# A change to a kernel

A Trainium2 kernel in raw Bass. Each change is traced through the code before it is run; then its result is given, and at the end why.

## The inputs

From the reference program:

~~~python
kernel_name = 'mk_adaln_d1_jaxref_r8_807a4a'
~~~

The reference program's inputs, by name, type and shape:

~~~text
L0_attn_x: float32 [16, 256, 128]
L0_attn_W_Q: float32 [128, 128]
L0_attn_W_K: float32 [128, 128]
L0_attn_W_V: float32 [128, 128]
L0_attn_W_O: float32 [128, 128]
L0_ffn_ln_w: float32 [128]
L0_ffn_Wg: float32 [128, 8]
L0_ffn_bg: float32 [8]
L0_ffn_W1a: float32 [8, 128, 512]
L0_ffn_b1a: float32 [8, 512]
L0_ffn_W1b: float32 [8, 128, 512]
L0_ffn_b1b: float32 [8, 512]
L0_ffn_W2: float32 [8, 512, 128]
L0_ffn_b2: float32 [8, 128]
L0_c: float32 [16, 128]
L0_wmod: float32 [128, 768]
~~~

## The kernel

This version passes the check below. Parts that the changes do not touch are left out, as marked.

~~~python
from contextlib import ExitStack
import numpy as np
import concourse.bass as bass
from concourse import mybir
F32 = mybir.dt.float32
F16 = mybir.dt.float16
BF16 = mybir.dt.bfloat16
I32 = mybir.dt.int32
U32 = mybir.dt.uint32
ALU = mybir.AluOpType
ACT = mybir.ActivationFunctionType
AX = mybir.AxisListType
P = 128
B, S, D = 16, 256, 128
H, DK = 16, 8
E, K, F = 8, 2, 512
NS = S // P
HG = 4
SLOT = P // HG
FB = F // P
TS = 256
NT = (B * S * K + E * (TS - 1)) // TS
REGION = B * S + TS
ROWS = E * REGION + TS
ROWW = D + 4
W_IDX, W_WGT = D, D + 1
NOUT = B * S * K
CHUNK = F // NS
SM_SCALE = float(1.0 / np.sqrt(np.float32(DK)))
EPS_LN = 1e-5
EPS_RMS = float(np.finfo(np.float32).eps)
MASKED = -1e30
C_COS, C_SIN, C_E, C_BASE, C_TOK, C_POW, C_J = 0, 8, 16, 24, 32, 36, 40
NC32 = C_J + NT + 1
class Steps:
    def __init__(self, sem, names):
        self.sem, self.names = sem, names.split()
    def after(self, n, name):
        return times(n, len(self.names), self.names.index(name) + 1)
def times(n, k, c=0):
    m, r, unroll = n
    return m * (unroll * k) + (r * k + c)
def plus(n, by):
    m, r, unroll = n
    return m + (r + by) // unroll, (r + by) % unroll, unroll
def due(count):
    return not isinstance(count, int) or count > 0
def build(nc, x_in, wq, wk, wv, wo, ln_w, wg, bg, w1a, b1a, w1b, b1b, w2, b2, c_in, wmod, const32,
          const16, constb, dummy_in, out):
    ctx = ExitStack()
    with ctx:
        def sb(name, shape, dt=F32):
            return ctx.enter_context(nc.sbuf_tensor(name, shape, dt))
        def sem(name):
            return ctx.enter_context(nc.semaphore(name))
        def steps(name, names):
            return Steps(sem(name), names)
        mod_rows = nc.dram_tensor("mod_rows", [B, 4 * D], F32).ap()
        rows = nc.dram_tensor("expert_rows", [ROWS, ROWW], F32).ap()
        outs = nc.dram_tensor("expert_outs", [NOUT, D], F32).ap()
# ... lines 61 to 73 left out
        shift_in = sb("shift_in", [P, B])
        w_hi = sb("w_hi", [P, 4, D], F16)
        w_lo = sb("w_lo", [P, 4, D], F16)
        wg_sb = sb("wg_sb", [P, E])
# ... lines 78 to 87 left out
        st0 = sb("st0", [P, NS, 6])
        mv0 = sb("mv0", [P, NS, 2])
        ve0 = sb("ve0", [P, NS])
        rstd0 = sb("rstd0", [P, NS])
        xhat0 = sb("xhat0", [P, NS, D])
        ht32 = sb("ht32", [P, S])
# ... lines 94 to 99 left out
        qk_tok = sb("qk_tok", [P, 2, NS, 2 * H, SLOT], F16)
        qk_t = sb("qk_t", [P, 2, 2 * HG, S], F16)
        k_pad = sb("k_pad", [P, 2, H, S], F16)
        nmax = sb("nmax", [P, H, 3])
        q_max = sb("q_max", [P, 2, HG, S], F16)
        v_aug = sb("v_aug", [P, 2, NS, H, SLOT])
        probs = sb("probs", [P, 4, S + P])
        o_t = sb("o_t", [P, 2, HG, S])
        mod_b = sb("mod_b", [P, 2, 4 * D])
        rsum = sb("rsum", [P, NS, H])
# ... lines 110 to 152 left out
        silu_a = sb("silu_a", [P, FB, TS])
        h32 = sb("h32", [P, FB, TS])
        hh = sb("hh", [P, 2, FB, TS], F16)
        hl = sb("hl", [P, 2, FB, TS], F16)
        yb = sb("yb", [P, 2, NS, D])
        y_sb = sb("y_sb", [P, 4, NS, D])
        gb_sb = k_pad[:, 0].rearrange("p h t -> p (h t)").bitcast(F32).rearrange("p (b d) -> p b d", d=D)
        free = we_lo[:].rearrange("p n f -> p (n f)").bitcast(F32)
        def last(start, blocks):
            return free[:, start * NS * D:(start + blocks) * NS * D]
        y_in = last(0, 8).rearrange("p (r s k d) -> p r s k d", s=NS, k=K, d=D)
        ysum = last(8, 4).rearrange("p (r s d) -> p r s d", s=NS, d=D)
        ygate = last(12, 4).rearrange("p (r s d) -> p r s d", s=NS, d=D)
        res = last(16, 4).rearrange("p (r s d) -> p r s d", s=NS, d=D)
        banks = [ctx.enter_context(nc.psum_tensor(f"bank{i}", [P, 512], F32)) for i in range(8)]
        row_bank, col_bank = banks[0:2], banks[2:4]
        o_bank, chain_a, chain_b, tail_bank = banks[4:8]
        chain_a16, chain_b16 = chain_a[:].bitcast(F16), chain_b[:].bitcast(F16)
        c_in_sem, w_in_sem, wmod_in_sem, consts_in = sem("c_in"), sem("w_in"), sem("wmod_in"), sem("consts_in")
        b1_in_sem, dummy_in_sem = sem("b1_in"), sem("dummy_in")
        x_in0, x_in1 = sem("x_in0"), sem("x_in1")
        moe_consts_in = sem("moe_consts_in")
        dummies_out = sem("dummies_out")
        mod_out, gb_in = sem("mod_out"), sem("gb_in")
        init_vec, init_pool = sem("init_vec"), sem("init_pool")
        setup_pe = steps("setup_pe", "c_t w_t mod_t b1_t")
        setup_act = steps("setup_act", "silu w_hi b1")
        setup_vec = steps("setup_vec", "scale shift copied w_lo abs_a abs_b sign_a sign_b sgn_a sgn_b gate_a gate_b plus1")
        wstage_in = [sem("wstage_in0"), sem("wstage_in1")]
        mod_in = [sem("mod_in0"), sem("mod_in1")]
        pad_in = [[[sem(f"pad_in{h}{p}{g}") for g in range(HG)] for p in range(2)] for h in range(2)]
        pe0 = steps("pe0", "x_t proj0 proj1 t0 t1")
        vecn = steps("vecn", "stats0 stats1 aggr0 aggr1 var xhat0 xhat1")
        pooln = steps("pooln", "rstd")
        vec0 = steps("vec0", "cos0 sin0a sin0b cos1 sin1a sin1b hi0 hi1")
        act0 = steps("act0", "h32 h_hi v0 v1 khi0 khi1 ev0 ev1 w_hi")
        pool0 = steps("pool0", "h_lo zero_m turn0 turn1 qlo0 klo0 qlo1 klo1 w_lo")
        rows_ready, max_ready = sem("rows_ready"), sem("max_ready")
        vec1 = steps("vec1", "m0a m1a m0b m1b")
        pe1 = steps("pe1", "ta tb")
        act1 = steps("act1", "v_aug eva evb")
        cols_ready, probs_ready, probs_used, group_saved = sem("cols_ready"), sem("probs_ready"), sem("probs_used"), sem("group_saved")
        pe3a = steps("pe3a", "o0 o1 on_t wo")
        vec3a = steps("vec3a", "rs0 on0 rs1 on1 on_lo gated")
        act3a = steps("act3a", "on_hi")
        pool3a = steps("pool3a", "resid")
        pe3b = steps("pe3b", "xn_t logits")
        vec3b = steps("vec3b", "stats0 stats1 aggr0 aggr1 var xhat0 xhat1 ms xn0 xn1 logits max0 max1 idx0 idx1 idxf chosen member gap")
        act3b = steps("act3b", "sq0 sq1 xn_t xn_hi egap")
        act_place = steps("act_place", "copy")
        pool3b = steps("pool3b", "rstd scaled shifted rms xn_lo")
        pe_rank = steps("pe_rank", "ranks")
        vec_place = steps("vec_place", "rank filled den w1 at w2 pos_f pos_i tok tok_on")
        sent = [sem("sent0"), sem("sent1")]
        table = sem("table")
        padded = sem("padded")
        g_arrived = [sem(f"g_arrived{r}") for r in range(4)]
        named = steps("named", "number weight")
        pe_x = sem("pe_x")
        act_x = sem("act_x")
        pe_ab, act_silu, vec_h, act_hh, vec_hl = sem("pe_ab"), sem("act_silu"), sem("vec_h"), sem("act_hh"), sem("vec_hl")
        pe_y, vec_y, act_y = sem("pe_y"), sem("vec_y"), sem("act_y")
        y_sent = [sem(f"y_sent{r}") for r in range(4)]
        y_back = [sem(f"y_back{r}") for r in range(4)]
        pool_sum, vec_gate, vec_res = sem("pool_sum"), sem("vec_gate"), sem("vec_res")
        out_done = [sem(f"out_done{r}") for r in range(4)]
        TABLE_STEPS = 18
        N_CONST = 3
        N_MOE_CONST = 4
        def number(n):
            return n // 2, n % 2, 2
        def pipeline(eng, iteration):
            def one(i):
                iteration(number(i), *(0 <= i + n < B for n in (-3, -2, -1, 0, 1, 2, 3)))
            for i in range(-3, 5):
                one(i)
            with eng.Fori(2, (B - 3) // 2) as m:
                iteration((m, 1, 2), *[True] * 7)
                iteration((m + 1, 0, 2), *[True] * 7)
            for i in range(B - 3, B + 3):
                one(i)
        def is_first(i, n):
            return isinstance(i[0], int) and times(i, 1) == n
        def tile_number(n):
            return n // 4, n % 4, 4
        def experts_of(eng):
            regs = [eng.alloc_register(f"expert{r}") for r in range(4)]
            before = [eng.alloc_register(f"expert_before{r}") for r in range(2)]
            def read(j):
                m, r, _ = j
                if r == 0:
                    for n in range(2):
                        eng.reg_mov(before[n], regs[2 + n] if due(times(j, 1)) else 0)
                    eng.load(regs, tile_e[0:1, bass.ds(4 * m, 4)])
                known = before + regs
                return [eng.snap(known[2 + r - n], min_val=0, max_val=E - 1) for n in range(3)]
            return read
        def pad_experts(eng, first):
            ends = [eng.alloc_register(f"end{n}") for n in range(4)]
            eng.load(ends, tab_i[0:1, 0, first:first + 4])
            for end in ends:
                v = eng.snap(end, min_val=0, max_val=ROWS - TS)
                eng.dma_start(rows[bass.ds(v, TS), :].rearrange("(s p) w -> p s w", p=P), dummy_sb[:]).then_inc(padded, 16)
        def in_fours(eng, first, end, body):
            start = max(4, (first + 3) // 4 * 4)
            for n in range(first, start):
                body((n // 4, n % 4, 4))
            eights = (end - start) // 8
            with eng.Fori(0, eights) as q:
                for r in range(8):
                    body((2 * q + (start // 4 + r // 4), r % 4, 4))
            for n in range(start + 8 * eights, end):
                body((n // 4, n % 4, 4))
# ... lines 266 to 271 left out
        def _(sp):
# ... lines 273 to 281 left out
            sp.dma_start(b2_sb[:], b2.unsqueeze(0).broadcast_to([P, E, D])).then_inc(moe_consts_in, 16)
            for n, b1 in enumerate((b1a, b1b)):
                sp.dma_start(b1_rows[:, n, :], b1.rearrange("e (c f) -> (e c) f", f=P)).then_inc(b1_in_sem, 16)
            sp.dma_start(dummy_sb[:], dummy_in.rearrange("(s p) w -> p s w", p=P)).then_inc(dummy_in_sem, 16)
            sp.wait_ge(init_pool, 2)
            def iteration(i, placing, routing, closing, s2, s1, s0, norm):
                if is_first(i, -1):
                    sp.wait_ge(setup_vec.sem, len(setup_vec.names))
                    sp.dma_start(mod_rows, mod_sb[:]).then_inc(mod_out, 16)
                    sp.wait_ge(dummy_in_sem, 16)
                    sp.dma_start(rows[E * REGION:, :].rearrange("(s p) w -> p s w", p=P), dummy_sb[:]).then_inc(dummies_out, 16)
                if is_first(i, 0):
                    sp.wait_ge(mod_out, 16)
                if s0:
                    b = plus(i, 2)
                    m, par, _ = b
                    if due(pool0.after(plus(b, -2), "w_lo")):
                        sp.wait_ge(pool0.sem, pool0.after(plus(b, -2), "w_lo"))
                    sp.dma_start(wstage[:, par, 0, :], w1a_v[m, par]).then_inc(wstage_in[par], 16)
                    sp.dma_start(wstage[:, par, 1, :], w1b_v[m, par]).then_inc(wstage_in[par], 16)
                    sp.dma_start(wstage[:, par, 2, :].rearrange("p (c d) -> p c d", d=D), w2_v[m, par]).then_inc(wstage_in[par], 16)
                if s2:
                    m, par, _ = i
                    if due(pool3b.after(plus(i, -2), "shifted")):
                        sp.wait_ge(pool3b.sem, pool3b.after(plus(i, -2), "shifted"))
                    sp.dma_start(mod_b[:, par, :], mod_rows[bass.ds(times(i, 1), 1), :].broadcast_to([P, 4 * D])).then_inc(mod_in[par], 16)
                if s0:
                    b = plus(i, 2)
                    par = b[1]
                    sp.wait_ge(act0.sem, act0.after(b, "ev1"))
                    for half in range(2):
                        if due(times(plus(b, -2), H, 8 * (half + 1))):
                            sp.wait_ge(cols_ready, times(plus(b, -2), H, 8 * (half + 1)))
                        for g in range(HG):
                            at = slice(SLOT * g, SLOT * g + SLOT)
                            heads = k_pad[at, par, :, :].rearrange("p (j g) t -> p j g t", g=HG)[:, 2 * half:2 * half + 2, g, :]
                            sp.dma_start(heads, qk_t[at, par, HG + 2 * half:HG + 2 * half + 2, :]).then_inc(pad_in[half][par][g], 16)
            pipeline(sp, iteration)
            sp.wait_ge(cols_ready, B * H)
            sp.dma_start(gb_sb, mod_rows[:, 3 * D:].unsqueeze(0).broadcast_to([P, B, D])).then_inc(gb_in, 16)
            sp.wait_ge(table, 1)
            pad_experts(sp, 0)
            sp.wait_ge(padded, 16 * E)
            sp.wait_ge(sent[0], 64 * B // 2)
            sp.wait_ge(sent[1], 64 * B // 2)
            sp.wait_ge(dummies_out, 16)
            sp.wait_ge(table, TABLE_STEPS)
            def load(j):
                r = j[1]
                if due(times(plus(j, -4), 1, 1)):
                    sp.wait_ge(pe_x, times(plus(j, -4), 1, 1))
                    sp.nop(nofuse=True)
                    sp.wait_ge(named.sem, named.after(plus(j, -4), "weight"))
                    sp.nop(nofuse=True)
                v = sp.value_load(tile_row[0:1, bass.ds(times(j, 1), 1)], min_val=0, max_val=ROWS - TS)
                sp.dma_start(g_in[:, r, :, :], rows[bass.ds(v, TS), :].rearrange("(s p) w -> p s w", p=P)).then_inc(g_arrived[r], 16)
            in_fours(sp, 0, NT, load)
            for r in range(4):
                sp.wait_ge(y_sent[r], 32 * ((NT - r + 3) // 4))
            back = outs.rearrange("(b s p k) d -> b p s k d", s=NS, p=P, k=K)
            def finish(n):
                m, r, _ = n
                if due(times(plus(n, -4), 1, 1)):
                    sp.wait_ge(pool_sum, times(plus(n, -4), 1, 1))
                sp.dma_start(y_in[:, r], back[times(n, 1)]).then_inc(y_back[r], 16)
            in_fours(sp, 0, B, finish)
            for r in range(4):
                sp.wait_ge(out_done[r], 16 * (B // 4))
        @block.gpsimd
        def _(pool):
            for par in range(2):
                nc.gpsimd.memset(k_pad[:, par].rearrange("p h t -> p (h t)").bitcast(F32), 0.0).then_inc(init_pool, 1)
            nc.gpsimd.memset(v_aug[:], 0.0).then_inc(init_pool, 1)
            pool.wait_ge(init_pool, 3)
            nc.gpsimd.memset(v_aug[:, :, :, :, DK:DK + 1], 1.0).then_inc(init_pool, 1)
            nc.gpsimd.memset(send[:], 0.0).then_inc(init_pool, 1)
            pool.wait_ge(consts_in, 16 * N_CONST)
            pool.wait_ge(init_vec, 2)
            power = c32[:, C_POW:C_POW + NS]
            def send_rows(b, n):
                s, k = n // K, n % K
                pool.wait_ge(vec_place.sem, vec_place.after(b, "tok"))
                pool.wait_ge(act_place.sem, act_place.after(b, "copy"))
                pool.nop(nofuse=True)
                pool.indirect_dma_start(out=rows, out_offset=bass.IndirectOffsetOnAxis(ap=pos_i[:, b[1], s, k:k + 1], axis=0),
                                        in_=send[:, b[1], k, s, :], in_offset=None).then_inc(sent[b[1]], 16)
            def iteration(i, placing, routing, closing, s2, s1, s0, norm):
                bn, b0, ba, bb, bs = plus(i, 3), plus(i, 2), plus(i, -1), plus(i, -2), plus(i, -3)
                if s0:
                    pool.wait_ge(act0.sem, act0.after(b0, "h_hi"))
                    nc.gpsimd.tensor_tensor(ht_lo[:], ht32[:], ht_hi[:], ALU.subtract).then_inc(pool0.sem, 1)
                    if due(pe1.after(plus(b0, -2), "tb")):
                        pool.wait_ge(pe1.sem, pe1.after(plus(b0, -2), "tb"))
                    pool.nop(nofuse=True)
                    nc.gpsimd.memset(qk_tok[:, b0[1], :, 0:H, 3 * DK:3 * DK + 1], 0.0).then_inc(pool0.sem, 1)
                if routing:
                    par = bb[1]
                    pool.wait_ge(vec3b.sem, vec3b.after(bb, "var"))
                    nc.gpsimd.tensor_tensor(rstd3[:], ve3[:], power, ALU.pow).then_inc(pool3b.sem, 1)
                    pool.wait_ge(vec3b.sem, vec3b.after(bb, "xhat1"))
                    nc.gpsimd.tensor_tensor(h_s[:], xhat3[:], mod_b[:, par, 2 * D:3 * D].unsqueeze(1).broadcast_to([P, NS, D]), ALU.mult).then_inc(pool3b.sem, 1)
                    pool.wait_ge(pool3b.sem, pool3b.after(bb, "scaled"))
                    nc.gpsimd.tensor_tensor(h_m[:], h_s[:], mod_b[:, par, D:2 * D].unsqueeze(1).broadcast_to([P, NS, D]), ALU.add).then_inc(pool3b.sem, 1)
                if s0:
                    add_turned(b0, 0)
                    add_turned(b0, 1)
                if routing:
                    pool.wait_ge(vec3b.sem, vec3b.after(bb, "ms"))
                    nc.gpsimd.tensor_tensor(rms[:], ms[:], power, ALU.pow).then_inc(pool3b.sem, 1)
                if s0:
                    low_parts(b0, 0)
                    low_parts(b0, 1)
                if placing:
                    send_rows(bs, 0)
                if placing:
                    send_rows(bs, 1)
                if norm:
                    pool.wait_ge(vecn.sem, vecn.after(bn, "var"))
                    nc.gpsimd.tensor_tensor(rstd0[:], ve0[:], power, ALU.pow).then_inc(pooln.sem, 1)
                if placing:
                    send_rows(bs, 2)
                if routing:
                    pool.wait_ge(act3b.sem, act3b.after(bb, "xn_hi"))
                    words = send[:, bb[1], 0, :, 0:D].bitcast(F16)
                    nc.gpsimd.tensor_tensor(words[:, :, D:2 * D], xn[:], words[:, :, 0:D], ALU.subtract).then_inc(pool3b.sem, 1)
                if closing:
                    pool.wait_ge(vec3a.sem, vec3a.after(ba, "gated"))
                    xs = x_sb[:, bass.ds(times(ba, NS), NS), :]
                    nc.gpsimd.tensor_tensor(xs, xs, gated[:], ALU.add).then_inc(pool3a.sem, 1)
                if placing:
                    send_rows(bs, 3)
                if s0:
                    at = bass.ds(times(b0, CHUNK), CHUNK)
                    pool.wait_ge(act0.sem, act0.after(b0, "w_hi"))
                    nc.gpsimd.tensor_tensor(we_lo[:, :, at], wstage[:, b0[1]], we_hi[:, :, at], ALU.subtract).then_inc(pool0.sem, 1)
            def add_turned(b, s):
                pool.wait_ge(vec0.sem, vec0.after(b, f"sin{s}b"))
                nc.gpsimd.tensor_tensor(turned[:, s], turn_c[:, s], turn_s[:, s], ALU.add).then_inc(pool0.sem, 1)
            def low_parts(b, s):
                slots = qk_tok[:, b[1], s].rearrange("p h (c w) -> p h c w", w=DK)
                pool.wait_ge(vec0.sem, vec0.after(b, f"hi{s}"))
                nc.gpsimd.tensor_tensor(slots[:, 0:H, 1, :], turned[:, s, 0:H], slots[:, 0:H, 0, :], ALU.subtract).then_inc(pool0.sem, 1)
                pool.wait_ge(act0.sem, act0.after(b, f"khi{s}"))
                nc.gpsimd.tensor_tensor(slots[:, H:, 2, :], turned[:, s, H:], slots[:, H:, 0, :], ALU.subtract).then_inc(pool0.sem, 1)
            pipeline(pool, iteration)
            def name_rows(j):
                m, r, _ = j
                pool.wait_ge(g_arrived[r], times((m, 0, 1), 16, 16))
                if due(times((m, 0, 1), 32)):
                    pool.wait_ge(y_sent[r], times((m, 0, 1), 32))
                pool.nop(nofuse=True)
                nc.gpsimd.tensor_copy(number_of[:, r], g_in[:, r, :, W_IDX].bitcast(I32)).then_inc(named.sem, 1)
                nc.gpsimd.tensor_copy(weight_of[:, r], g_in[:, r, :, W_WGT]).then_inc(named.sem, 1)
            def scatter(j, more=True):
                r = j[1]
                if more:
                    name_rows(plus(j, 2))
                pool.wait_ge(act_y, times(j, NS, NS))
                pool.nop(nofuse=True)
                for s in range(NS):
                    pool.indirect_dma_start(out=outs, out_offset=bass.IndirectOffsetOnAxis(ap=number_of[:, r, s:s + 1], axis=0),
                                            in_=y_sb[:, r, s, :], in_offset=None, bounds_check=NOUT - 1, oob_is_err=False).then_inc(y_sent[r], 16)
# ... lines 444 to 448 left out
            def finish(n):
                m, r, _ = n
                pool.wait_ge(y_back[r], times((m, 0, 1), 16, 16))
                if due(times(plus(n, -4), 1, 1)):
                    pool.wait_ge(vec_gate, times(plus(n, -4), 1, 1))
                nc.gpsimd.tensor_tensor(ysum[:, r], y_in[:, r, :, 0, :], y_in[:, r, :, 1, :], ALU.add).then_inc(pool_sum, 1)
            in_fours(pool, 0, B, finish)
        @block.scalar
        def _(act):
# ... lines 458 to 465 left out
            act.wait_ge(setup_pe.sem, 2)
            nc.scalar.activation(w_hi[:], banks[2][:].rearrange("p (n d) -> p n d", d=D), ACT.Copy).then_inc(setup_act.sem, 1)
            act.wait_ge(setup_vec.sem, 2)
            act.wait_ge(init_pool, 4)
            def iteration(i, placing, routing, closing, s2, s1, s0, norm):
                b0, b1, ba, bb, bs = plus(i, 2), plus(i, 1), plus(i, -1), plus(i, -2), plus(i, -3)
                if is_first(i, -1):
                    act.wait_ge(setup_pe.sem, 4)
                    nc.scalar.activation(b1_sb[:], o_bank[:, 0:2 * E * FB].rearrange("p (n c) -> p n c", n=2), ACT.Copy).then_inc(setup_act.sem, 1)
                for k in range(H):
                    if s2:
# ... lines 477 to 479 left out
                        nc.scalar.activation(probs[:, k % 4], col_bank[k % 2][:, 0:S + P], ACT.Exp, scale=SM_SCALE).then_inc(probs_ready, 1)
                        if k % HG == 1 and k > 1:
                            save_group(i, k // HG - 1)
                    if closing and k == 1:
                        save_group(ba, HG - 1)
                    if s2 and k == 1:
                        save_queries(i, 1)
                    if s1:
                        if k == 2:
                            act.wait_ge(act0.sem, act0.after(b1, "v1"))
                            nc.scalar.activation(v_aug[:, b1[1], :, :, 0:DK], v_sb[:, b1[1]].rearrange("p s (h w) -> p s h w", w=DK), ACT.Copy).then_inc(act1.sem, 1)
                        if k == 9:
                            save_queries(b1, 0)
                    if placing and k == 5:
                        act.wait_ge(pool3b.sem, pool3b.after(bs, "xn_lo"))
                        nc.scalar.activation(send[:, bs[1], 1, :, 0:D].bitcast(F16), send[:, bs[1], 0, :, 0:D].bitcast(F16), ACT.Copy).then_inc(act_place.sem, 1)
                    if closing and k == 10:
                        act.wait_ge(pe3a.sem, pe3a.after(ba, "on_t"))
                        nc.scalar.activation(on_hi[:], tail_bank[:, 0:S], ACT.Copy).then_inc(act3a.sem, 1)
                    if routing:
                        if k == 6:
# ... lines 501 to 503 left out
                        if k == 12:
                            act.wait_ge(pe3b.sem, pe3b.after(bb, "xn_t"))
                            nc.scalar.activation(xn_t[:], chain_a[:, 0:S], ACT.Copy).then_inc(act3b.sem, 1)
                        if k == 13:
                            if due(times((bb[0], 0, 1), 64)):
                                act.wait_ge(sent[bb[1]], times((bb[0], 0, 1), 64))
                            nc.scalar.activation(send[:, bb[1], 0, :, 0:D].bitcast(F16)[:, :, 0:D], xn[:], ACT.Copy).then_inc(act3b.sem, 1)
                        if k == 15:
                            act.wait_ge(vec3b.sem, vec3b.after(bb, "gap"))
                            nc.scalar.activation(egap[:], gap[:], ACT.Exp).then_inc(act3b.sem, 1)
                    if s0:
                        if k == 0:
                            act.wait_ge(pe0.sem, pe0.after(b0, "x_t"))
                            at = bass.ds(times(b0, 1), 1)
                            nc.scalar.activation(ht32[:], chain_a[:, 0:S], ACT.Identity, scale=scale_in[:, at], bias=shift_in[:, at]).then_inc(act0.sem, 1)
                            nc.scalar.activation(ht_hi[:], chain_a[:, 0:S], ACT.Identity, scale=scale_in[:, at], bias=shift_in[:, at]).then_inc(act0.sem, 1)
                        if k in (3, 4):
                            t = k - 3
                            act.wait_ge(pe0.sem, pe0.after(b0, f"proj{t}"))
                            nc.scalar.activation(v_sb[:, b0[1], t, :], (chain_b, chain_a)[t][:, 2 * D:3 * D], ACT.Copy).then_inc(act0.sem, 1)
                        if k in (7, 8):
                            t = k - 7
                            act.wait_ge(pool0.sem, pool0.after(b0, f"turn{t}"))
                            slots = qk_tok[:, b0[1], t].rearrange("p h (c w) -> p h c w", w=DK)
                            nc.scalar.activation(slots[:, H:, 0:2, :], turned[:, t, H:].unsqueeze(2).broadcast_to([P, H, 2, DK]), ACT.Copy).then_inc(act0.sem, 1)
                        if k in (10, 12):
                            t = (k - 10) // 2
                            act.wait_ge(pe0.sem, pe0.after(b0, f"t{t}"))
                            half = (chain_a16, chain_b16)[t]
                            nc.scalar.activation(qk_t[:, b0[1], :, P * t:P * t + P], half.rearrange("p (j t) -> p j t", t=P), ACT.Copy).then_inc(act0.sem, 1)
                        if k == 14:
                            act.wait_ge(wstage_in[b0[1]], times((b0[0], 0, 1), 48, 48))
                            nc.scalar.activation(we_hi[:, :, bass.ds(times(b0, CHUNK), CHUNK)], wstage[:, b0[1]], ACT.Copy).then_inc(act0.sem, 1)
            def save_group(b, j):
                act.wait_ge(probs_used, times(b, H, HG * (j + 1)))
                nc.scalar.activation(o_t[:, b[1], j, :], o_bank[:, 0:S], ACT.Copy).then_inc(group_saved, 1)
            def save_queries(b, half):
                act.wait_ge(pe1.sem, pe1.after(b, "t" + "ab"[half]))
                nc.scalar.activation(q_max[:, b[1], 2 * half:2 * half + 2, :], chain_b16[:, 0:2 * S].rearrange("p (j t) -> p j t", t=S), ACT.Copy).then_inc(act1.sem, 1)
            pipeline(act, iteration)
            nc.scalar.preload_act_table(ACT.Silu)
            act.wait_ge(table, 1)
            pad_experts(act, 4)
            act.wait_ge(table, TABLE_STEPS)
            def save_x(j):
                act.wait_ge(pe_x, times(j, 1, 1))
                if due(times(plus(j, -2), FB, FB)):
                    act.wait_ge(pe_ab, times(plus(j, -2), FB, FB))
                nc.scalar.activation(xt[:, j[1] % 2], (chain_a16, chain_b16)[j[1] % 2][:, 0:2 * TS].rearrange("p (h t) -> p h t", t=TS), ACT.Copy).then_inc(act_x, 1)
            def high(j, f):
                act.wait_ge(vec_h, times(j, FB, f + 1))
                if due(times(plus(j, -2), 1, 1)):
                    act.wait_ge(pe_y, times(plus(j, -2), 1, 1))
                nc.scalar.activation(hh[:, j[1] % 2, f], h32[:, f], ACT.Copy).then_inc(act_hh, 1)
            def weigh(j):
                r = j[1]
                if due(times((j[0], 0, 1), 32)):
                    act.wait_ge(y_sent[r], times((j[0], 0, 1), 32))
                act.wait_ge(vec_y, times(j, 1, 1))
                act.wait_ge(named.sem, named.after(j, "weight"))
                for s in range(NS):
                    nc.scalar.activation(y_sb[:, r, s], yb[:, r % 2, s], ACT.Copy, scale=weight_of[:, r, s:s + 1]).then_inc(act_y, 1)
            experts = experts_of(act)
            def tile(j, more=True, finished=True):
# ... lines 568 to 588 left out
            def store(n):
                m, r, _ = n
                act.wait_ge(vec_res, times(n, 1, 1))
                act.dma_start(out_v[times(n, 1)], res[:, r]).then_inc(out_done[r], 16)
            in_fours(act, 0, B, store)
        @block.vector
        def _(vec):
# ... lines 596 to 600 left out
            def statistics(b, vecs, st):
                for s in range(NS):
                    nc.vector.bn_stats(st[:, s], x_sb[:, bass.ds(times(b, NS, s), 1), :].rearrange("p o d -> p (o d)")).then_inc(vecs.sem, 1)
            def moments(b, vecs, st, mv):
                vec.wait_ge(vecs.sem, vecs.after(b, "stats1"))
                vec.nop(nofuse=True)
                for s in range(NS):
                    nc.vector.bn_aggr(mv[:, s], st[:, s]).then_inc(vecs.sem, 1)
            def variance(b, vecs, mv, ve):
                vec.wait_ge(vecs.sem, vecs.after(b, "aggr1"))
                nc.vector.tensor_scalar(ve[:], mv[:, :, 1], EPS_LN, None, ALU.add).then_inc(vecs.sem, 1)
            def normed(b, vecs, pools, mv, rstd, xhat):
                vec.wait_ge(pools.sem, pools.after(b, "rstd"))
                for s in range(NS):
                    nc.vector.tensor_scalar(xhat[:, s], x_sb[:, bass.ds(times(b, NS, s), 1), :].rearrange("p o d -> p (o d)"),
                                            mv[:, s, 0:1], rstd[:, s:s + 1], ALU.subtract, ALU.mult).then_inc(vecs.sem, 1)
            def turn(b, s):
                qk = (chain_b, chain_a)[s][:, 0:2 * D].rearrange("p (h w) -> p h w", w=DK)
                w = DK // 2
                vec.wait_ge(act0.sem, act0.after(b, f"v{s}"))
                halves = (chain_b, chain_a)[s][:, 0:2 * D].rearrange("p (h w) -> p h w", w=w)
                nc.vector.tensor_tensor(turn_c[:, s].rearrange("p h (u w) -> p (h u) w", w=w), halves,
                                        cos[:, s].unsqueeze(1).broadcast_to([P, 4 * H, w]), ALU.mult).then_inc(vec0.sem, 1)
                sn = sin[:, s].unsqueeze(1).broadcast_to([P, 2 * H, w])
                nc.vector.scalar_tensor_tensor(out=turn_s[:, s, :, 0:w], in0=qk[:, :, w:], scalar=-1.0, in1=sn, op0=ALU.mult, op1=ALU.mult).then_inc(vec0.sem, 1)
                nc.vector.tensor_tensor(turn_s[:, s, :, w:], qk[:, :, 0:w], sn, ALU.mult).then_inc(vec0.sem, 1)
            def high_queries(b, s):
                vec.wait_ge(pool0.sem, pool0.after(b, f"turn{s}"))
                slots = qk_tok[:, b[1], s].rearrange("p h (c w) -> p h c w", w=DK)
                nc.vector.tensor_copy(slots[:, 0:H, 0:3:2, :], turned[:, s, 0:H].unsqueeze(2).broadcast_to([P, H, 2, DK])).then_inc(vec0.sem, 1)
            def max_of(b, k):
                vec.wait_ge(rows_ready, times(b, H, k + 1))
                nc.vector.tensor_reduce(nmax[:, k], row_bank[k % 2][:, 0:3 * P].rearrange("p (c t) -> p c t", t=P), AX.X, ALU.max, negate=True).then_inc(max_ready, 1)
            def place_max(b, half):
                vec.wait_ge(max_ready, times(b, H, 8 * (half + 1)))
                heads = slice(8 * half, 8 * half + 8)
                nc.vector.tensor_copy(qk_tok[:, b[1], 0, heads, 3 * DK], nmax[:, heads, 0]).then_inc(vec1.sem, 1)
                nc.vector.tensor_tensor(qk_tok[:, b[1], 1, heads, 3 * DK], nmax[:, heads, 1], nmax[:, heads, 2], ALU.min).then_inc(vec1.sem, 1)
            def divide(b, s):
                vec.wait_ge(pe3a.sem, pe3a.after(b, f"o{s}"))
                o = tail_bank[:].rearrange("p (h w) -> p h w", w=SLOT)
                nc.vector.reciprocal(rsum[:, s], o[:, :, DK]).then_inc(vec3a.sem, 1)
                vec.wait_ge(vec3a.sem, vec3a.after(b, f"rs{s}"))
                nc.vector.tensor_tensor(o_n[:, s].rearrange("p (h w) -> p h w", w=DK), o[:, :, 0:DK],
                                        rsum[:, s].unsqueeze(2).broadcast_to([P, H, DK]), ALU.mult).then_inc(vec3a.sem, 1)
            def low_out(b):
                vec.wait_ge(act3a.sem, act3a.after(b, "on_hi"))
                nc.vector.tensor_tensor(on_lo[:], tail_bank[:, 0:S], on_hi[:], ALU.subtract).then_inc(vec3a.sem, 1)
            def gate_out(b):
                m, par, _ = b
                vec.wait_ge(pe3a.sem, pe3a.after(b, "wo"))
                vec.wait_ge(mod_in[par], times((m, 0, 1), 16, 16))
                nc.vector.tensor_tensor(gated[:], tail_bank[:, 0:S].rearrange("p (s d) -> p s d", d=D),
                                        mod_b[:, par, 0:D].unsqueeze(1).broadcast_to([P, NS, D]), ALU.mult).then_inc(vec3a.sem, 1)
            def mean_square(b):
                vec.wait_ge(act3b.sem, act3b.after(b, "sq1"))
                nc.vector.tensor_scalar(ms[:], ssum[:], 1.0 / D, EPS_RMS, ALU.mult, ALU.add).then_inc(vec3b.sem, 1)
            def scale_norm(b):
                vec.wait_ge(pool3b.sem, pool3b.after(b, "rms"))
                for s in range(NS):
                    nc.vector.scalar_tensor_tensor(out=xn[:, s], in0=h_m[:, s], scalar=rms[:, s:s + 1], in1=lnw_sb[:], op0=ALU.mult, op1=ALU.mult).then_inc(vec3b.sem, 1)
# ... lines 662 to 709 left out
                if k == 10:
                    vec.wait_ge(vec_place.sem, vec_place.after(b, "tok"))
                    nc.vector.tensor_scalar(tok[:], tok[:], float(S * K), None, ALU.add).then_inc(vec_place.sem, 1)
            def iteration(i, placing, routing, closing, s2, s1, s0, norm):
                bn, b0, b1, ba, bb, bs = plus(i, 3), plus(i, 2), plus(i, 1), plus(i, -1), plus(i, -2), plus(i, -3)
                if is_first(i, -2):
                    set_up()
                if is_first(i, 0):
                    vec.wait_ge(moe_consts_in, 16 * N_MOE_CONST)
                for k in range(H):
                    if s1:
                        max_of(b1, k)
                        if k == 7:
                            place_max(b1, 0)
                    if s0:
                        if k in (5, 6):
                            turn(b0, k - 5)
                        if k in (7, 8):
                            high_queries(b0, k - 7)
                    if closing:
                        if k == 4:
                            divide(ba, 0)
                        if k == 8:
                            divide(ba, 1)
                        if k == 11:
                            low_out(ba)
                        if k == 14:
                            gate_out(ba)
                    if norm:
                        if k == 10:
                            if is_first(bn, 0):
                                vec.wait_ge(x_in0, 16)
                            if is_first(bn, 2):
                                vec.wait_ge(x_in1, 16)
                            statistics(bn, vecn, st0)
                        if k == 11:
                            moments(bn, vecn, st0, mv0)
                        if k == 12:
                            variance(bn, vecn, mv0, ve0)
                        if k == 14:
                            normed(bn, vecn, pooln, mv0, rstd0, xhat0)
                    if routing:
                        if k == 0:
                            vec.wait_ge(pool3a.sem, pool3a.after(bb, "resid"))
                            statistics(bb, vec3b, st3)
                        if k == 1:
                            moments(bb, vec3b, st3, mv3)
                        if k == 3:
                            normed(bb, vec3b, pool3b, mv3, rstd3, xhat3)
                        if k == 7:
                            mean_square(bb)
                        if k == 9:
                            scale_norm(bb)
                        if k >= 13:
                            route(bb, k - 13)
                    if placing:
                        place(bs, k)
                    if routing and k == 1:
                        variance(bb, vec3b, mv3, ve3)
                if s1:
                    place_max(b1, 1)
            def set_up():
                vec.wait_ge(setup_pe.sem, 3)
                nc.vector.tensor_scalar(scale_in[:], banks[1][:, B:2 * B], 1.0, None, ALU.add).then_inc(setup_vec.sem, 1)
                nc.vector.tensor_copy(shift_in[:], banks[1][:, 0:B]).then_inc(setup_vec.sem, 1)
                nc.vector.tensor_copy(mod_sb[:], banks[3][0:B, :]).then_inc(setup_vec.sem, 1)
                vec.wait_ge(setup_act.sem, 2)
                nc.vector.tensor_tensor(w_lo[:], banks[2][:].rearrange("p (n d) -> p n d", d=D), w_hi[:], ALU.subtract).then_inc(setup_vec.sem, 1)
                gate = mod_sb[:].rearrange("p (g d) -> p g d", d=D)
                vec.wait_ge(setup_vec.sem, 4)
# ... lines 780 to 833 left out
            def low(j, f):
                vec.wait_ge(act_hh, times(j, FB, f + 1))
                nc.vector.tensor_tensor(hl[:, j[1] % 2, f], h32[:, f], hh[:, j[1] % 2, f], ALU.subtract).then_inc(vec_hl, 1)
            experts = experts_of(vec)
            def tile(j, finished=True):
# ... lines 839 to 841 left out
                for f in range(FB):
                    vec.wait_ge(act_silu, times(j, FB, f + 1))
                    if due(times(plus(j, -1), FB, f + 1)):
                        vec.wait_ge(vec_hl, times(plus(j, -1), FB, f + 1))
                    nc.vector.scalar_tensor_tensor(out=h32[:, f], in0=banks[f][:, TS:2 * TS], scalar=b1_sb[:, 1, bass.ds(e * FB + f, 1)],
                                                   in1=silu_a[:, f], op0=ALU.add, op1=ALU.mult).then_inc(vec_h, 1)
                    if f >= 2:
# ... lines 849 to 852 left out
            def bias_out(j, e):
                vec.wait_ge(pe_y, times(j, 1, 1))
                if due(times(plus(j, -2), NS, NS)):
                    vec.wait_ge(act_y, times(plus(j, -2), NS, NS))
                y = (o_bank, tail_bank)[j[1] % 2]
                nc.vector.tensor_tensor(yb[:, j[1] % 2], y[:, 0:NS * D].rearrange("p (s d) -> p s d", d=D),
                                        b2_sb[:, bass.ds(e, 1), :].broadcast_to([P, NS, D]), ALU.add).then_inc(vec_y, 1)
# ... lines 860 to 866 left out
            def finish(n):
                m, r, _ = n
                vec.wait_ge(pool_sum, times(n, 1, 1))
                nc.vector.tensor_tensor(ygate[:, r], ysum[:, r], gb_sb[:, bass.ds(times(n, 1), 1), :].broadcast_to([P, NS, D]), ALU.mult).then_inc(vec_gate, 1)
                vec.wait_ge(vec_gate, times(n, 1, 1))
                if due(times((m, 0, 1), 16)):
                    vec.wait_ge(out_done[r], times((m, 0, 1), 16))
                nc.vector.tensor_tensor(res[:, r], ygate[:, r], x_sb[:, bass.ds(times(n, NS), NS), :], ALU.add).then_inc(vec_res, 1)
            in_fours(vec, 0, B, finish)
        @block.tensor
        def _(pe):
            mm = nc.tensor.matmul
            def halves(o, l_hi, l_lo, r_hi, r_lo, start=True, stop=True):
                mm(o, l_hi, r_hi, start=start, stop=False, skip_group_check=True)
                mm(o, l_hi, r_lo, start=False, stop=False, skip_group_check=True)
                return mm(o, l_lo, r_hi, start=False, stop=stop, skip_group_check=True)
# ... lines 883 to 892 left out
            mm(banks[3][0:B, :], silu_c[:], wmod_sb[:, 2 * D:6 * D], start=True, stop=True).then_inc(setup_pe.sem, 1)
            pe.wait_ge(consts_in, 16 * N_CONST)
            pe.wait_ge(init_vec, 2)
            def turn_biases():
                pe.wait_ge(b1_in_sem, 32)
                for n in range(2):
                    t = nc.tensor.transpose(o_bank[:, E * FB * n:E * FB * (n + 1)], b1_rows[:, n, :], ident32[0:E * FB, 0:E * FB])
                t.then_inc(setup_pe.sem, 1)
            def project(b, s):
                at = slice(P * s, P * s + P)
                o = (chain_b, chain_a)[s][:, 0:3 * D]
                halves(o, ht_hi[:, at], ht_lo[:, at], w_hi[:, 0:3, :].rearrange("p n d -> p (n d)"), w_lo[:, 0:3, :].rearrange("p n d -> p (n d)")).then_inc(pe0.sem, 1)
            def turn_tile(b, s):
                o = (chain_a16, chain_b16)[s]
                tok_q = qk_tok[:, b[1], s].rearrange("p (j g) w -> p j (g w)", g=HG)
                for j in range(2 * HG):
                    t = nc.tensor.transpose(o[:, P * j:P * j + P], tok_q[:, j, :], ident16)
                t.then_inc(pe0.sem, 1)
            def turn_max(b, half):
                for j in range(2):
                    for s in range(NS):
                        q = qk_tok[:, b[1], s].rearrange("p (j g) w -> p j (g w)", g=HG)[:, 2 * half + j, :]
                        t = nc.tensor.transpose(chain_b16[:, S * j + P * s:S * j + P * s + P], q, ident16)
                t.then_inc(pe1.sem, 1)
            def masks(o, mask):
                diagonal = o[:, 0:4 * P].rearrange("p (c t) -> p c t", t=2 * P)[:, :, 0:P]
                return mm(diagonal, ident16, mask.unsqueeze(1).broadcast_to([P, 2, P]), start=False, stop=True, skip_group_check=True)
            def scores_by_query(b, k):
                j, par = k // HG, b[1]
                if k % 8 < HG:
                    pe.wait_ge(pad_in[k // 8][par][k % HG], times((b[0], 0, 1), 16, 16))
                if due(times(b, H, k - 1)):
                    pe.wait_ge(max_ready, times(b, H, k - 1))
                o = row_bank[k % 2]
                mm(o[:, 0:P], qk_t[:, par, j, 0:P], k_pad[:, par, k, 0:P], start=True, stop=False, skip_group_check=True)
                mm(o[:, P:3 * P], qk_t[:, par, j, P:], k_pad[:, par, k, :], start=False, stop=False, skip_group_check=True)
                masks(o, mask_q).then_inc(rows_ready, 1)
            def scores_by_key(b, k):
                j, par = k // HG, b[1]
                if k % 8 == 0:
                    pe.wait_ge(act1.sem, act1.after(b, "ev" + "ab"[k // 8]))
                if due(times(b, H, k - 1)):
                    pe.wait_ge(probs_ready, times(b, H, k - 1))
                o = col_bank[k % 2]
                mm(o[:, 0:S], k_pad[:, par, k, 0:P], q_max[:, par, j, :], start=True, stop=False, skip_group_check=True)
                mm(o[:, S:S + P], k_pad[:, par, k, P:], q_max[:, par, j, P:], start=False, stop=False, skip_group_check=True)
                masks(o, mask_k).then_inc(cols_ready, 1)
            def values(b, k):
                g, par = k % HG, b[1]
                if g == 0:
                    if due(times(b, HG, k // HG)):
                        pe.wait_ge(group_saved, times(b, HG, k // HG))
                pe.wait_ge(probs_ready, times(b, H, k + 1))
                at = slice(SLOT * g, SLOT * g + SLOT)
                mm(o_bank[at, 0:S], v_aug[:, par, 0, k, :], probs[:, k % 4, 0:S], start=True, stop=False, skip_group_check=True)
                mm(o_bank[at, P:S], v_aug[:, par, 1, k, :], probs[:, k % 4, S:], start=False, stop=True, skip_group_check=True).then_inc(probs_used, 1)
            def out_rows(b, s):
                if s == 0:
                    pe.wait_ge(group_saved, times(b, HG, HG))
                    if due(vec_place.after(plus(b, -2), "filled")):
                        pe.wait_ge(vec_place.sem, vec_place.after(plus(b, -2), "filled"))
                else:
                    pe.wait_ge(vec3a.sem, vec3a.after(b, "on0"))
                for j in range(HG):
                    t = nc.tensor.transpose(tail_bank[:, P * j:P * j + P], o_t[:, b[1], j, P * s:P * s + P], ident32[:])
                t.then_inc(pe3a.sem, 1)
            def ranks(b):
                pe.wait_ge(vec3b.sem, vec3b.after(b, "member"))
                two = member[:].rearrange("p s e -> p (s e)")
                mm(tail_bank[:, 0:2 * E], before16, two, start=True, stop=False, skip_group_check=True)
                mm(tail_bank[:, E:2 * E], ones16, member[:, 0], start=False, stop=False, skip_group_check=True)
                mm(tail_bank[:, 2 * E:3 * E], ones16, member[:, 0], start=False, stop=False, skip_group_check=True)
                mm(tail_bank[:, 2 * E:3 * E], ones16, member[:, 1], start=False, stop=True, skip_group_check=True).then_inc(pe_rank.sem, 1)
            def iteration(i, placing, routing, closing, s2, s1, s0, norm):
                b0, b1, ba, bb, bs = plus(i, 2), plus(i, 1), plus(i, -1), plus(i, -2), plus(i, -3)
                if is_first(i, -1):
# ... lines 969 to 972 left out
                for k in range(H):
# ... lines 974 to 977 left out
                    if k < 2 and closing:
                        values(ba, H - 2 + k)
                    if k % HG == 3 and s2:
                        values(i, k - 3)
                    if k >= 2 and k % HG != 2 and s2:
                        values(i, k - 2)
                    if k == 0 and placing:
# ... lines 985 to 987 left out
                    if k == 1 and s2:
                        pe.wait_ge(vec1.sem, vec1.after(i, "m1b"))
                        if s1:
                            pe.wait_ge(act0.sem, act0.after(b1, "ev1"))
                        turn_max(i, 1)
                    if k == 9 and s1:
# ... lines 994 to 999 left out
                    if closing:
# ... lines 1001 to 1009 left out
                        if k == 13:
                            pe.wait_ge(vec3a.sem, vec3a.after(ba, "on_lo"))
                            for s in range(NS):
                                at = slice(P * s, P * s + P)
                                t = halves(tail_bank[:, at], on_hi[:, at], on_lo[:, at], w_hi[:, 3], w_lo[:, 3], start=(s == 0))
                            t.then_inc(pe3a.sem, 1)
                    if s0:
                        if k == 0:
                            pe.wait_ge(vecn.sem, vecn.after(b0, "xhat1"))
                            if due(act0.after(plus(b0, -1), "ev0")):
                                pe.wait_ge(act0.sem, act0.after(plus(b0, -1), "ev0"))
                            if placing:
                                pe.wait_ge(vec3b.sem, vec3b.after(bs, "logits"))
# ... lines 1023 to 1025 left out
                        if k == 3:
                            if is_first(i, -2):
                                pe.wait_ge(setup_vec.sem, 4)
                            pe.wait_ge(pool0.sem, pool0.after(b0, "h_lo"))
                            if due(act0.after(plus(b0, -1), "ev1")):
                                pe.wait_ge(act0.sem, act0.after(plus(b0, -1), "ev1"))
                            if s2:
                                pe.wait_ge(act1.sem, act1.after(i, "evb"))
# ... lines 1034 to 1045 left out
                    if routing:
                        if k == 12:
                            pe.wait_ge(act0.sem, act0.after(b0 if s0 else number(B - 1), "ev0"))
                            if due(vec3b.after(plus(bb, -1), "logits")):
                                pe.wait_ge(vec3b.sem, vec3b.after(plus(bb, -1), "logits"))
# ... lines 1051 to 1061 left out
            def turn_rows(j):
                r = j[1]
                pe.wait_ge(g_arrived[r], times((j[0], 0, 1), 16, 16))
                if due(times(plus(j, -2), 1, 1)):
                    pe.wait_ge(act_x, times(plus(j, -2), 1, 1))
                o = (chain_a16, chain_b16)[r % 2]
                for h in range(2):
                    for s in range(NS):
                        words = g_in[:, r, s, 0:D].bitcast(F16)
                        t = nc.tensor.transpose(o[:, TS * h + P * s:TS * h + P * s + P], words[:, D * h:D * h + D], ident16)
                t.then_inc(pe_x, 1)
# ... lines 1073 to 1105 left out
            def tile_and_last(j, more=True):
                e, last = hidden(j, more)
                project_out(plus(j, -1), last)
                return e
# ... lines 1110 to 1130 left out
    after = p[None, :] > p[:, None]
# ... lines 1132 to 1135 left out
_INS = ['L0_attn_x', 'L0_attn_W_Q', 'L0_attn_W_K', 'L0_attn_W_V', 'L0_attn_W_O', 'L0_ffn_ln_w', 'L0_ffn_Wg', 'L0_ffn_bg',
        'L0_ffn_W1a', 'L0_ffn_b1a', 'L0_ffn_W1b', 'L0_ffn_b1b', 'L0_ffn_W2', 'L0_ffn_b2', 'L0_c', 'L0_wmod']
def kernel(**inputs):
# ... lines 1139 to 1147 left out
    for name, a in named:
        arrays[f"in_{name}_dram"] = a
        args.append(nc.dram_tensor(f"in_{name}_dram", a.shape, _mybir.dt.from_np(a.dtype), kind="ExternalInput").ap())
    o = nc.dram_tensor("out_0_dram", (B, S, D), F32, kind="ExternalOutput").ap()
# ... lines 1152 to 1155 left out
~~~

## The check

Each version is built for the chip and then run in the instruction-level simulator with its race detector on. The run must end, and the outputs must be finite and agree with the reference within bounds. A version can fail by a data race, a semaphore race, a deadlock, NaN or inf, wrong values, a read of memory that it has not written, or a refusal by the build. The simulator fills memory that was never written with NaN and refuses most reads of bytes that still belong to an earlier tile.

## Change 1, to the kernel above

~~~diff
--- before.py
+++ after.py
@@ -185,7 +185,7 @@
         vecn = steps("vecn", "stats0 stats1 aggr0 aggr1 var xhat0 xhat1")
         pooln = steps("pooln", "rstd")
         vec0 = steps("vec0", "cos0 sin0a sin0b cos1 sin1a sin1b hi0 hi1")
-        act0 = steps("act0", "h32 h_hi v0 v1 khi0 khi1 ev0 ev1 w_hi")
+        act0 = steps("act0", "h32 h_hi v0 v1 khi0 khi1 ev0 ev1_keys ev1 w_hi")
         pool0 = steps("pool0", "h_lo zero_m turn0 turn1 qlo0 klo0 qlo1 klo1 w_lo")
         rows_ready, max_ready = sem("rows_ready"), sem("max_ready")
         vec1 = steps("vec1", "m0a m1a m0b m1b")
@@ -308,7 +308,7 @@
                 if s0:
                     b = plus(i, 2)
                     par = b[1]
-                    sp.wait_ge(act0.sem, act0.after(b, "ev1"))
+                    sp.wait_ge(act0.sem, act0.after(b, "ev1_keys"))
                     for half in range(2):
                         if due(times(plus(b, -2), H, 8 * (half + 1))):
                             sp.wait_ge(cols_ready, times(plus(b, -2), H, 8 * (half + 1)))
@@ -391,13 +391,13 @@
                 if s0:
                     low_parts(b0, 0)
                     low_parts(b0, 1)
+                if norm:
+                    pool.wait_ge(vecn.sem, vecn.after(bn, "var"))
+                    nc.gpsimd.tensor_tensor(rstd0[:], ve0[:], power, ALU.pow).then_inc(pooln.sem, 1)
                 if placing:
                     send_rows(bs, 0)
                 if placing:
                     send_rows(bs, 1)
-                if norm:
-                    pool.wait_ge(vecn.sem, vecn.after(bn, "var"))
-                    nc.gpsimd.tensor_tensor(rstd0[:], ve0[:], power, ALU.pow).then_inc(pooln.sem, 1)
                 if placing:
                     send_rows(bs, 2)
                 if routing:
@@ -530,7 +530,12 @@
                             t = (k - 10) // 2
                             act.wait_ge(pe0.sem, pe0.after(b0, f"t{t}"))
                             half = (chain_a16, chain_b16)[t]
-                            nc.scalar.activation(qk_t[:, b0[1], :, P * t:P * t + P], half.rearrange("p (j t) -> p j t", t=P), ACT.Copy).then_inc(act0.sem, 1)
+                            half = half.rearrange("p (j t) -> p j t", t=P)
+                            if t == 0:
+                                nc.scalar.activation(qk_t[:, b0[1], :, 0:P], half, ACT.Copy).then_inc(act0.sem, 1)
+                            else:
+                                nc.scalar.activation(qk_t[:, b0[1], HG:, P:], half[:, HG:], ACT.Copy).then_inc(act0.sem, 1)
+                                nc.scalar.activation(qk_t[:, b0[1], 0:HG, P:], half[:, 0:HG], ACT.Copy).then_inc(act0.sem, 1)
                         if k == 14:
                             act.wait_ge(wstage_in[b0[1]], times((b0[0], 0, 1), 48, 48))
                             nc.scalar.activation(we_hi[:, :, bass.ds(times(b0, CHUNK), CHUNK)], wstage[:, b0[1]], ACT.Copy).then_inc(act0.sem, 1)
@@ -736,17 +741,17 @@
                         if k == 14:
                             gate_out(ba)
                     if norm:
-                        if k == 10:
+                        if k == 7:
                             if is_first(bn, 0):
                                 vec.wait_ge(x_in0, 16)
                             if is_first(bn, 2):
                                 vec.wait_ge(x_in1, 16)
                             statistics(bn, vecn, st0)
-                        if k == 11:
+                        if k == 8:
                             moments(bn, vecn, st0, mv0)
-                        if k == 12:
+                        if k == 9:
                             variance(bn, vecn, mv0, ve0)
-                        if k == 14:
+                        if k == 13:
                             normed(bn, vecn, pooln, mv0, rstd0, xhat0)
                     if routing:
                         if k == 0:
@@ -919,6 +924,8 @@
                 return mm(diagonal, ident16, mask.unsqueeze(1).broadcast_to([P, 2, P]), start=False, stop=True, skip_group_check=True)
             def scores_by_query(b, k):
                 j, par = k // HG, b[1]
+                if k == 0:
+                    pe.wait_ge(act0.sem, act0.after(b, "ev1"))
                 if k % 8 < HG:
                     pe.wait_ge(pad_in[k // 8][par][k % HG], times((b[0], 0, 1), 16, 16))
                 if due(times(b, H, k - 1)):
~~~

### Trace

1. Hunks in order.
 - `act0` gains the name `ev1_keys` before `ev1`, making ten names.
 - SP's wait before the `k_pad` DMAs moves from `ev1` to `ev1_keys`. It touches `qk_t`, `k_pad` and `pad_in`.
 - GpSimd's `rstd0` power moves ahead of `send_rows(bs, 0)` and `send_rows(bs, 1)`. It touches `ve0`, `rstd0` and `pooln`.
 - ScalarE's copy for t = 1 splits in two, keys then queries. It touches `chain_b16` and `qk_t[.., P:]`.
 - VectorE moves `statistics` from k 10 to 7, `moments` from 11 to 8, `variance` from 12 to 9 and `normed` from 14 to 13. These touch `st0`, `mv0`, `ve0` and `xhat0`.
 - `scores_by_query` waits for `ev1` at k == 0.

2. Counts of `act0`. One trip with s0 increments at k = 0 (h32, h_hi: 1, 2), k = 3, 4 (v0, v1: 3, 4), k = 7, 8 (khi0, khi1: 5, 6), k = 10 (ev0: 7), k = 12 (keys 8, queries 9) and k = 14 (w_hi: 10). That is ten increments against ten names, in the order of the names. For b = 0, `ev1_keys` is 8 and `ev1` is 9. For b = 7 they are 78 and 79, and for b = 15 they are 158 and 159. The printed waits call `after(...)` and follow the new length. All increments come from ScalarE, whose queue the Trainium skill ("PSUM — Partial Sum Buffer") calls strict FIFO, so count 8 is met by the key copy. No semaphore race arises here.

3. Shapes of the split copy. `chain_b16` is [128, 1024] in F16, and the rearrange gives [128, 8, 128]. `half[:, HG:]` is [128, 4, 128]. `qk_t[:, b0[1], HG:, P:]` is [128, 4, 128], since `qk_t` is [P, 2, 8, 256]. The query copy has the same shape from `0:HG`. Together they cover exactly the old region. The t = 0 copy is unchanged in extent, because `0:P` is `P * t:P * t + P`. The PSUM operands are reads starting at F16 element 512 or 0, both aligned, and the writes go to SBUF. The operands are legal.

4. Does the DMA read bytes not yet written? It reads `qk_t[at, par, HG + 2 * half:HG + 2 * half + 2, :]`, which is slots 4..5 or 6..7 over all 256 tokens. Tokens 0..127 come from ev0 (count 7) and tokens 128..255 from the key copy (count 8). `sp.wait_ge(act0.sem, act0.after(b, "ev1_keys"))` covers both. The query copy may run alongside, but it writes slots 0..3. Within one parity those end before element 1024, and the DMA starts at 1024. The accesses share no byte.

5. Who orders the query copy with PE? `scores_by_query` reads `qk_t[:, par, j, P:]` with j = 0..3, which is the second copy's output. Formerly this followed through `pad_in`, which came after ev1. That chain now proves only count 8. The added `pe.wait_ge(act0.sem, act0.after(b, "ev1"))` at k == 0 demands count 9 before the first matmul of each batch, and heads 1..15 follow in PE's program order. For b = 0 the wait is 9. For a loop batch it is times(b, 10, 9). The read is ordered.

6. Can that PE wait deadlock? Before the change PE already waited at k = 0 for `pad_in`, which needed the whole ev1 copy. The new wait asks for an event that was already a prerequisite. ScalarE gained no wait between the two copies. No new cycle appears.

7. Reuse of `chain_b16`. Both copies read it, and a later PE write must wait for the second one. `turn_max(i, 1)` waits for `act0.after(b1, "ev1")` when s1 holds. `project` at k == 3 waits for `act0.after(plus(b0, -1), "ev1")`. These names now mean the query copy, the last reader. Lines 994 to 999, before the other `turn_max`, are left out. That call is for b1 at k == 9, in the trip after b1's ev1, and PE has passed the k == 3 wait in a trip with s0. In the drain trip where s0 is false, `turn_max(i, 1)` at k == 1 with s1 true still waits for b1's ev1. The bank is guarded.

8. Write-after-read on `qk_t`. ScalarE writes parity par for b0 while batch i = b0 - 2 had used it. Batch i's query scores run in the previous trip, behind its `pad_in` waits, so its DMA reads have ended too. ScalarE waits for `pe0.after(b0, "t1")`, issued by PE later still, and PE's matmuls complete in program order. Both new pieces follow that same wait, so the split opens nothing.

9. Earlier DMA into `k_pad`. The overwritten heads 0..7 or 8..15 of batch b - 2 are protected by `cols_ready` at times(b - 2, 16, 8) or 16. These waits are untouched. For b = 2 they are 8 and 16. Starting after the key copy rather than after the query copy does not alter them.

10. VectorE's moved statistics. Are the `x_sb` rows there? `is_first(bn, 0)` and `is_first(bn, 2)` waits moved along with `statistics`, so trip -3 waits for `x_in0` and trip -1 for `x_in1` ahead of the reads. The residual add by GpSimd touches batch ba, other rows.
 `st0`: its last reader is `bn_aggr` of the previous batch, and `variance` waited for `aggr1`.
 `mv0`: `normed` of the previous batch read it. `moments` waits for `stats1` of the new batch, a count above the previous `xhat1`, so those reads are complete. For bn = 1 the wait is 7 + 2 = 9, against `xhat1` at 7.
 `ve0`: its previous reader is the power, and `normed` waited for `rstd`.

11. `rstd0`. GpSimd overwrites it after `vecn.after(bn, "var")`. For bn = 1 that is 7 + 5 = 12, beyond the previous `xhat1` at 7, so the old scalar reads are over. `normed` waits for `pooln` before reading the new value. The RAW and WAR pairs both hold.

12. `xhat0` is written one k earlier, at 13. Its previous contents, batch b0, are read by PE's transpose at k == 0. VectorE's `turn(b0, 0)` at k = 5 waits for v0, which waits for `proj0`, issued by PE after x_t. So the reads have ended before k = 13. In trip -3 there is no earlier user. Trips at the tail, i = 13 and later, have norm false.

13. Could GpSimd and VectorE wait on each other? GpSimd now waits for `var` straight after `low_parts(b0, 1)`. VectorE reaches `variance` at k = 9, after `high_queries` at 7 and 8, which need `turn0` and `turn1`, already issued by GpSimd. In the same k, `scale_norm` comes after `variance` and needs `rms`, issued before `low_parts`. `max_of(b1, 9)` needs PE scores, whose `pad_in` belongs to batch b1 and whose DMAs were issued for the preceding trip. `divide(ba, 1)` at k = 8 needs PE and `on0`. None of these printed waits needs `send_rows(bs, 0)` or `(bs, 1)` of this trip. The body of `place` is partly left out. Its reuse waits on `sent` are not printed.

14. The reverse side: `send_rows` waits for `tok` and `copy` of bs. `copy` at ScalarE k = 5 needs `xn_lo(bs)` from the previous trip. `tok` depends on VectorE progress. VectorE's wait for `rstd` at k = 13 is now met before the sends, so one dependency of VectorE on the sends is gone. In trip -3 GpSimd has only the power, and VectorE supplies `var` = 5. No cycle closes.

15. The riskiest new access is PE's read of `qk_t[:, par, j, P:]`, since `pad_in` no longer implies the query copy. The line `pe.wait_ge(act0.sem, act0.after(b, "ev1"))` orders it. Counts, shapes, reuse and queue order all close on printed lines, and arithmetic is unchanged. What remains is the unseen part of `place` and the hidden PE lines. The forecast is a pass.

Verdict before the run: it passes the check (chance of passing: 91 in 100).

### Result

The version passed the check.

## Why change 1 passed

A near version failed with a data race:

~~~text
RaceCondition: Single-core race (core 0)
READ(qk_t) without proper synchronization with prior op WRITE(qk_t) which is Activation instruction #15, but this READ is only synchronized with Activation instructions through #14.
Prior Instruction I-1786 : ACT Activation out=[dt.float16@qk_t_set+128:[[4096, 128], [256, 4], [1, 128]]] in=[dt.float16@bank6_set:[[1024, 128], [1, 512]], 0, 1, 0] func=ActivationFunctionType.Copy  update:S[act0]++1
[cut]
~~~

From that version to this one:

~~~diff
--- before.py
+++ after.py
@@ -392,11 +392,11 @@
                     low_parts(b0, 0)
                     low_parts(b0, 1)
+                if norm:
+                    pool.wait_ge(vecn.sem, vecn.after(bn, "var"))
+                    nc.gpsimd.tensor_tensor(rstd0[:], ve0[:], power, ALU.pow).then_inc(pooln.sem, 1)
                 if placing:
                     send_rows(bs, 0)
                 if placing:
                     send_rows(bs, 1)
-                if norm:
-                    pool.wait_ge(vecn.sem, vecn.after(bn, "var"))
-                    nc.gpsimd.tensor_tensor(rstd0[:], ve0[:], power, ALU.pow).then_inc(pooln.sem, 1)
                 if placing:
                     send_rows(bs, 2)
@@ -752,5 +752,5 @@
                         if k == 9:
                             variance(bn, vecn, mv0, ve0)
-                        if k == 12:
+                        if k == 13:
                             normed(bn, vecn, pooln, mv0, rstd0, xhat0)
                     if routing:
@@ -925,4 +925,6 @@
             def scores_by_query(b, k):
                 j, par = k // HG, b[1]
+                if k == 0:
+                    pe.wait_ge(act0.sem, act0.after(b, "ev1"))
                 if k % 8 < HG:
                     pe.wait_ge(pad_in[k // 8][par][k % HG], times((b[0], 0, 1), 16, 16))
~~~

The easiest place to break is the query half of `qk_t`. SP now issues the `k_pad` DMAs after `ev1_keys`, so their `pad_in` increments prove the key copy but not the later copy into `qk_t[:, b0[1], 0:HG, P:]`. The matmul in `scores_by_query` reads `qk_t[:, par, j, P:]` with j from 0 to 3, which is exactly what that later copy writes. The added `pe.wait_ge(act0.sem, act0.after(b, "ev1"))` at k == 0 asks for count 9 for b = 0 (19 for b = 1), and the remaining heads follow on the PE queue.

The near version lacked this line. Its message names the write I-1786: offset 128, four blocks at step 256, 128 elements each, from bank6, which is `chain_b`. That is the query copy. The reader was synchronized one Activation instruction short, through #14 and not #15. The message does not print the reader; it is likely the `scores_by_query` matmul, since the DMA reads only slots 4 to 7. In the kernel before the change one copy filled both halves, and `pad_in` came after its `ev1`.

The deciding rule, that a read must be synchronized with the prior write, is in the message. The two other differing hunks move the `rstd0` power and `normed` and do not order `qk_t`.

The trace in hindsight. The forecast was right. Step 5 decided it: `pad_in` now proves only count 8, and the new wait asks for 9. Recounted: ten increments per batch; `ev1` at 9, 79 and 159 for b = 0, 7 and 15; key slots from element 1024; `vecn` waits of 9 and 12 against `xhat1` at 7. Step 8 rests partly on left-out PE lines for the place of the `t1` transposes, step 7 partly on lines 994 to 999, and steps 13 and 14 on the unprinted part of `place`. The pass settles, for the simulator, the doubts about deadlock and reuse there; a chip run is not run.

To carry over. When one copy is split and a DMA's wait is moved to the first piece, check each reader that was ordered with the second piece only through that DMA's semaphore, and find the wait that now covers it.
